# A change to a kernel

A Trainium2 kernel in raw Bass. Each change is traced through the code before it is run; then its result is given, and at the end why.

## The inputs

From the reference program:

~~~python
kernel_name = 'mk_audio_tower_d1_tok_audfeat256_c0a4a2'
~~~

The reference program's inputs, by name, type and shape:

~~~text
x: float32 [128, 1000, 16]
L0_tok_W: float32 [256, 256]
L0_tok_b: float32 [256]
L0_tok_gamma: float32 [256]
L0_tok_beta: float32 [256]
L0_attn_Wq: float32 [256, 256]
L0_attn_bq: float32 [256]
L0_attn_Wk: float32 [256, 256]
L0_attn_bk: float32 [256]
L0_attn_Wv: float32 [256, 256]
L0_attn_bv: float32 [256]
L0_attn_scale: float32 [1]
L0_ffn_router_w1: float32 [256, 128]
L0_ffn_router_b1: float32 [128]
L0_ffn_router_w2: float32 [128, 6]
L0_ffn_router_b2: float32 [6]
L0_ffn_expert_w1: float32 [6, 256, 256]
L0_ffn_expert_b1: float32 [6, 256]
L0_ffn_expert_w2: float32 [6, 256, 256]
L0_ffn_expert_b2: float32 [6, 256]
L0_ffn_expert_w3: float32 [6, 256, 256]
L0_ffn_expert_b3: float32 [6, 256]
~~~

## The kernel

This version passes the check below. Parts that the changes do not touch are left out, as marked.

~~~python
from contextlib import ExitStack
import numpy as np
import concourse.bass as bass
from concourse import mybir
F32 = mybir.dt.float32
F32R = mybir.dt.float32r
BF16 = mybir.dt.bfloat16
I32 = mybir.dt.int32
U32 = mybir.dt.uint32
ALU = mybir.AluOpType
ACT = mybir.ActivationFunctionType
AX_X = mybir.AxisListType.X
P = 128
BATCH, SEQ, FEAT = 128, 1000, 16
PATCH, STRIDE = 16, 8
TOK = (SEQ - PATCH) // STRIDE + 1
ROWS_X = SEQ * FEAT // P
D = 256
DC = D // P
NE, TOPK = 6, 2
E8 = 8
EPS = 1e-5
GB = 4
G = BATCH // GB
GT = GB * TOK
NTOK = BATCH * TOK
DEPTH = 5
RING = 3
SENT = 4
TILE = 512
TB = TILE // P
REGION = NTOK + TILE
NT = (NTOK * TOPK + NE * (TILE - 1)) // TILE
REC = D + E8 + 1
SLOTS = 4
WSLOTS = 2
AHEAD = 2
NCHUNK = NE * 3 * DC
assert NCHUNK == G + DEPTH - 1
SMALL = 2 * DC + D + E8
LN1_N, AV_N, TOPK_N, POS_N = 25, 14, 25, 4
ADDED = 16 * TB
SPARE = NT - NTOK * TOPK // TILE
LAST = 3
LAST_SLOT = (G - LAST) % SENT
FIRST_SENT = 16 * GB * TOPK * len(range(LAST_SLOT, G - LAST, SENT))
ALL_SENT = FIRST_SENT + 16 * GB * TOPK * LAST
ROWS_AT, NEEDS_AT, EXPERTS_AT, ADDS_AT = 12, 17, 19, 20
def wait(eng, sem, value):
    if value <= 0:
        return
    eng.wait_ge(sem, value)
def wait_apart(eng, sem, value, passed):
    eng.wait_ge(sem, value)
    eng.sem_inc(passed, 1)
def audio_tower(nc, x, tok_w, tok_b, tok_gamma, tok_beta, wq, bq, wk, bk, wv, bv, scale,
                rw1, rb1, rw2, rb2, eweights, esmall, out):
    with ExitStack() as ctx:
        def sb(name, shape, dt=F32):
            return ctx.enter_context(nc.sbuf_tensor(name, shape, dt))
        def sem(name):
            return ctx.enter_context(nc.semaphore(name))
        banks = [ctx.enter_context(nc.psum_tensor(f"bank{i}", [P, 512], F32)) for i in range(8)]
        rows_dram = nc.dram_tensor("expert_rows", [NE * REGION + SPARE * TILE, REC], F32, kind="Internal").ap()
        split_dram = nc.dram_tensor("split_weights", [NCHUNK, P, 2 * D], F32, kind="Internal").ap()
        ident = sb("ident", [P, P])
        before = sb("before", [P, P], BF16)
        ones = sb("ones", [P, P], BF16)
# ... lines 69 to 72 left out
        rw2_sb = sb("rw2_sb", [P, NE])
        gamma_bc, beta_bc = sb("gamma_bc", [P, D]), sb("beta_bc", [P, D])
# ... lines 75 to 80 left out
        neghalf = sb("neghalf", [P, GB])
        tokid = sb("tokid", [P, GB])
        pad_rows = sb("pad_rows", [P, TB, REC])
        h = sb("h", [P, RING, GB, D])
        rec = sb("rec", [P, SENT, GB, REC])
        stats = sb("stats", [P, 3, GB, 6])
        mv = sb("mv", [P, 3, GB, 2])
        vareps = sb("vareps", [P, 3, GB])
        rstd = sb("rstd", [P, 3, GB])
        nmr = sb("nmr", [P, 2, GB])
        negmax, rinv = sb("negmax", [P, GB]), sb("rinv", [P, GB])
        logits, lshift, pexp, pn, mx = (sb(n, [P, GB, E8]) for n in ("logits", "lshift", "pexp", "pn", "mx"))
# ... lines 93 to 99 left out
        picked = sb("picked", [P, GB * E8], BF16)
# ... lines 101 to 124 left out
        with ExitStack() as part_a:
            def sba(name, shape, dt=F32):
                return part_a.enter_context(nc.sbuf_tensor(name, shape, dt))
# ... lines 128 to 153 left out
        S = {n: sem(n) for n in (
# ... lines 155 to 159 left out
            "txT_ps", "tx_act", "tx_lo", "h1_ps", "h1_v", "h1_split", "h2_ps", "h2_v", "h2_split",
            "tail_kept", "y_ps", "y_dve", "y_gated", "dve_passed", "pool_passed", "sp_passed", "first_loaded")}
        x_loaded = [sem(f"x_loaded{i}") for i in range(RING)]
        h2_stored = [sem(f"h2_stored{i}") for i in range(RING)]
        scattered = [sem(f"scattered{i}") for i in range(SENT)]
        raw_loaded = [sem(f"raw_loaded{i}") for i in range(RING)]
        w_stored = [sem(f"w_stored{i}") for i in range(RING)]
# ... lines 167 to 170 left out
        N_TOK = 16 * 3
        N_CONST = 16 * 13
        def uses(slot, ring):
            return (G - slot + ring - 1) // ring
        def pipeline(step):
            def straight(it):
                def group_of(s):
                    g = it - s
                    return (g, g % RING, g // RING) if 0 <= g < G else None
                step(it, group_of)
            for it in range(G + DEPTH - 1):
                straight(it)
        def write_pads(eng, experts):
            eng.wait_ge(S["table"], 1)
            for e in experts:
                at = eng.value_load(pad_at[0:1, e:e + 1], min_val=0, max_val=NE * REGION)
                eng.dma_start(rows_dram[bass.ds(at, TILE), :].rearrange("(p j) n -> p (j n)", p=P),
                              pad_rows[:].rearrange("p j n -> p (j n)")).then_inc(S["pads_written"], 16)
        def slot_of(it, group_of):
            return it % RING, it // RING
        def bank_read(eng, *uses):
            for s, g, count in uses:
                if 0 <= g < G:
                    eng.wait_ge(s, count)
                    return
        def fetched(slot, rnd):
            return (rnd * (SLOTS // WSLOTS) + slot // WSLOTS + 1) * 16
        def landed(t, slot, rnd):
            return (rnd * (SLOTS // 2) + slot // 2 + 1) * ADDED if t >= 0 else 0
        def tiles(step):
            for t in range(NT + 1):
                step(t, t % SLOTS, t // SLOTS)
        block = ctx.enter_context(nc.Block())
        @block.sync
        def _(sp):
            def const(dst, src):
                sp.dma_start(dst, src).then_inc(S["const_loaded"], 16)
            def load_x(g, slot):
                wait(sp, S["xT_low"], g - RING + 1)
                sp.dma_start(x_in[:, slot, :], x[:, bass.ds(g * (GB * ROWS_X), GB * ROWS_X)]
                             ).then_inc(x_loaded[slot], 16)
            def load_chunk(n, slot, rnd):
                wait(sp, S["w_low"], n - RING + 1)
                sp.dma_start(raw_w[:, slot, :], eweights[bass.ds(n, 1), :, :].rearrange("o p n -> (o p) n")
                             ).then_inc(raw_loaded[slot], 16)
# ... lines 216 to 226 left out
            def spare_rows():
                for i in range(2):
                    sp.dma_start(out[NTOK + i * TILE:NTOK + (i + 1) * TILE, :].rearrange("(p j) n -> p j n", p=P),
                                 pad_rows[:, :, 0:D]).then_inc(S["dummy_cleared"], 16)
                for i in range(SPARE):
                    at = NE * REGION + i * TILE
                    src = pad_rows[:] if i % 2 == 0 else xg[:, 0, :, :]
                    sp.dma_start(rows_dram[at:at + TILE, :].rearrange("(p j) n -> p (j n)", p=P),
                                 src.rearrange("p j n -> p (j n)")).then_inc(S["dummy_cleared"], 16)
            sp.wait_ge(S["pool_const"], 18)
            def step(it, group_of):
# ... lines 238 to 253 left out
                if G - 1 <= it < G - 1 + AHEAD:
                    slot = it - (G - 1)
                    for i in range(RING):
                        sp.wait_ge(w_stored[i], 16 * (3 * DC // RING))
                    sp.dma_start(w_sb[slot][:].rearrange("p a c b n -> p (a c) (b n)").bitcast(F32),
                                 split_dram[0:3 * DC, :, :].rearrange("q p n -> p q n")).then_inc(S["first_loaded"], 16)
                    sp.dma_start(small[:, slot, :], esmall[0, :, :]).then_inc(S["first_loaded"], 16)
                if group_of(2):
                    g, slot, rnd = group_of(2)
                    sp.wait_ge(S["av"], g * AV_N + 1 + GB)
                    sp.dma_start(out[bass.ds(g * GT, GT), :].rearrange("(b p) n -> p b n", p=TOK),
                                 h[0:TOK, slot, :, :]).then_inc(h2_stored[slot], 16)
            pipeline(step)
            def expert_of(t):
                return sp.value_load(exp_tab[0:1, bass.ds(t, 1)], min_val=0, max_val=NE - 1)
            def load_layers(t, layers):
                expert = expert_of(t)
                fresh = sp.value_load(wload_tab[0:1, bass.ds(t, 1)], min_val=0, max_val=1)
                for n in layers:
                    sp.dma_start(w_sb[t % WSLOTS][:, n, :, :, :].rearrange("p c b n -> p c (b n)").bitcast(F32),
                                 split_dram[bass.ds(expert * (3 * DC) + n * DC, DC), :, :].rearrange("q p n -> p q n"),
                                 cond=fresh != 0).then_inc(w_loaded[t % WSLOTS][n], 16)
            def load_small(t):
                expert = expert_of(t)
                fresh = sp.value_load(load_tab[0:1, bass.ds(t, 1)], min_val=0, max_val=1)
                sp.dma_start(small[:, t % SLOTS, :], esmall[bass.ds(expert, 1), :, :].rearrange("o p n -> (o p) n"),
                             cond=fresh != 0).then_inc(small_loaded[t % SLOTS], 16)
            def row_of(t):
                return sp.value_load(row_tab[0:1, bass.ds(t, 1)], min_val=0, max_val=NE * REGION + (SPARE - 1) * TILE)
            def load_rows(slot, row):
                sp.dma_start(xg[:, slot, :, :].rearrange("p j n -> p (j n)"),
                             rows_dram[bass.ds(row, TILE), :].rearrange("(p j) n -> p (j n)", p=P)
                             ).then_inc(rows_loaded[slot], 16)
            def first_tile_rows(t):
                row = row_of(t)
                sp.wait_ge(S["table"], NEEDS_AT)
                need = sp.value_load(need_tab[0:1, t:t + 1], min_val=FIRST_SENT, max_val=ALL_SENT)
                wait_apart(sp, scattered[LAST_SLOT], need, S["sp_passed"])
                load_rows(t, row)
# ... lines 293 to 311 left out
            def next_rows(t):
                if t < NT:
                    wait_apart(sp, S["txT_ps"], (t - SLOTS + 1) * 2, S["sp_passed"])
                    wait_apart(sp, S["tail_kept"], (t - SLOTS + 1) * 2, S["sp_passed"])
                    load_rows(t % SLOTS, row_of(t))
# ... lines 317 to 334 left out
        def _(pool):
# ... lines 336 to 367 left out
            def inverse_std(which, ready, g):
                pool.tensor_scalar(vareps[0:TOK, which, :], mv[0:TOK, which, :, 1], EPS, None,
                                   ALU.add).then_inc(ready, 1)
                pool.wait_ge(ready, g * 2 + 1)
                pool.tensor_tensor(rstd[0:TOK, which, :], vareps[0:TOK, which, :], neghalf[0:TOK, :],
                                   ALU.pow).then_inc(ready, 1)
            def scatter(g, pieces):
                slot = g % SENT
                sent = scattered[slot if g < G - LAST else LAST_SLOT]
                for n in pieces:
                    if g == G - 1 and n == GB * TOPK - 1:
                        pool.wait_ge(S["pads_written"], 16 * NE)
                    j, k = divmod(n, TOPK)
                    pool.indirect_dma_start(
                        rows_dram, bass.IndirectOffsetOnAxis(ap=row_i[0:TOK, slot, j, k:k + 1], axis=0),
                        rec[0:TOK, slot, j, :], None).then_inc(sent, 16)
            def step(it, group_of):
                x0, x2, x4, x5 = (group_of(s) for s in (0, 2, 4, 5))
                if x0:
                    g, slot, rnd = x0
                    wait_apart(pool, S["ln1"], g * LN1_N + 2 * GB, S["pool_passed"])
                    inverse_std(0, S["rstd1"], g)
                if x5:
                    scatter(x5[0], range(3, 6))
                if x0:
                    g, slot, rnd = x0
                    wait(pool, S["xn1_ready"], g * GB)
                    wait_apart(pool, S["ln1"], g * LN1_N + 6 * GB, S["pool_passed"])
                    inverse_std(1, S["rstd2"], g)
                if x5:
                    scatter(x5[0], range(6, 8))
                if x2:
                    g, slot, rnd = x2
                    wait(pool, S["xn2_ready"], g * GB)
                    wait_apart(pool, S["av"], g * AV_N + 1 + 3 * GB, S["pool_passed"])
                    inverse_std(2, S["rstd3"], g)
                if x4:
                    g, slot, rnd = x4
                    pool.wait_ge(S["pos"], (g + 1) * POS_N)
                    pool.wait_ge(S["topk"], (g + 1) * TOPK_N)
                    wait_apart(pool, S["xn2_ready"], (g + 1) * GB, S["pool_passed"])
                    scatter(g, range(3 if g < G - 1 else GB * TOPK))
            pipeline(step)
            for i in range(RING):
                pool.wait_ge(h2_stored[i], 16 * uses(i, RING))
            pool.wait_ge(S["dummy_cleared"], 16 * (2 + SPARE))
            pool.wait_ge(S["table"], ADDS_AT)
            def add_tile(t, slot, rnd):
                if t == 0:
                    return
                s = (slot - 1) % SLOTS
                ys = (slot - 1) % 2
                if t in (2, 3):
                    pool.wait_ge(y_added[1 - ys], ADDED)
                elif t > 3:
                    at = pool.value_load(add_tab[0:1, bass.ds(t - 1, 1)], min_val=ADDED, max_val=NT * ADDED)
                    pool.wait_ge(y_added[1 - ys], at)
                wait_apart(pool, S["y_gated"], t * TB, S["pool_passed"])
                for j in range(TB):
                    pool.indirect_dma_start(
                        out, bass.IndirectOffsetOnAxis(ap=tail[:, s, j, E8:].bitcast(I32), axis=0),
                        yo[:, ys, j, :], None, compute_op=ALU.add).then_inc(y_added[ys], 16)
            tiles(add_tile)
        @block.tensor
        def _(pe):
            pe.wait_ge(S["pool_const"], 20)
            def product(bank, lhs, rhs, first, last):
                for n, (a, b) in enumerate(((0, 0), (0, 1), (1, 0))):
                    mm = pe.matmul(bank, lhs[a], rhs[b], start=(first and n == 0), stop=(last and n == 2))
                return mm
# ... lines 438 to 464 left out
            def step(it, group_of):
# ... lines 466 to 475 left out
                if x2:
                    g, slot, rnd = x2
                    pe.wait_ge(S["q_sb"], g * 2 + 2)
                    bank_read(pe, (S["topk"], it - 4, (it - 4) * TOPK_N + 1), (S["probs_ready"], it - 3, (it - 3) * GB + GB))
                    for j in range(GB):
                        for c in range(DC):
                            mm = pe.matmul(banks[5][0:TOK, j * TOK:(j + 1) * TOK], qT[:, c, j * TOK:(j + 1) * TOK],
# ... lines 483 to 503 left out
                if x3:
                    g, slot, rnd = x3
                    for c in range(DC):
                        if c == 0:
                            bank_read(pe, (S["xn2T_sb"], it - 4, (it - 4) * 2 + 1))
                        else:
                            bank_read(pe, (S["pT_sb"], it - 3, it - 2), (S["pos"], it - 5, (it - 5) * POS_N + 1),
                                      (S["xn2T_sb"], it - 4, (it - 4) * 2 + 2))
                        for j in range(GB):
                            pe.wait_ge(S["xn2_ready"], g * GB + j + 1)
                            mm = pe.transpose(banks[3 + c][:, j * TOK:(j + 1) * TOK],
                                              rec[0:TOK, g % SENT, j, c * P:(c + 1) * P], ident[0:TOK, 0:TOK])
# ... lines 516 to 518 left out
                if x1:
                    g, slot, rnd = x1
                    pe.wait_ge(S["xn1T_sb"], g * 4 + 4)
                    pe.wait_ge(S["xn1T_low"], g * 2 + 2)
                    bank_read(pe, (S["q_sb"], it - 2, (it - 2) * 2 + 1))
                    for m in range(DC):
                        for c in range(DC):
                            mm = product(banks[m][:, 0:GT], [proj["q"][:, b, c, m * P:(m + 1) * P] for b in range(2)],
                                         [xn1T_hi[:, c, :], xn1T_lo[:, c, :]], c == 0, c == DC - 1)
                        mm.then_inc(S["q_ps"], 1)
                if x4:
                    g, slot, rnd = x4
                    pe.wait_ge(S["topk"], g * TOPK_N + 18)
                    bank_read(pe, (S["xn2T_sb"], it - 3, (it - 3) * 2 + 2), (S["pT_sb"], it - 3, it - 2),
                              (S["pos"], it - 5, (it - 5) * POS_N + 1))
                    W = GB * E8
                    pe.matmul(banks[4][0:TOK, 0:W], before[0:TOK, 0:TOK], picked[0:TOK, :], start=True, stop=False,
                              skip_group_check=True)
                    for k in range(1, GB):
                        pe.matmul(banks[4][0:TOK, k * E8:W], ones[0:TOK, 0:TOK], picked[0:TOK, 0:W - k * E8],
                                  start=False, stop=False, skip_group_check=True)
                    for k in range(GB):
                        mm = pe.matmul(banks[4][0:TOK, W:W + E8], ones[0:TOK, 0:TOK], picked[0:TOK, k * E8:(k + 1) * E8],
                                       start=False, stop=(k == GB - 1), skip_group_check=True)
                    mm.then_inc(S["pos_ps"], 1)
                if x2:
                    g, slot, rnd = x2
                    bank_read(pe, (S["pos"], it - 4, (it - 4) * POS_N + 1), (S["xn2T_sb"], it - 3, (it - 3) * 2 + 2),
                              (S["pT_sb"], it - 3, it - 2))
                    for j in range(GB):
                        pe.wait_ge(S["probs_ready"], g * GB + j + 1)
                        mm = pe.transpose(banks[4][0:TOK + 1, j * TOK:(j + 1) * TOK], probs[0:TOK, j, :],
                                          ident[0:TOK, 0:TOK])
                    mm.then_inc(S["pT_ps"], 1)
                if x3:
                    g, slot, rnd = x3
                    pe.wait_ge(S["xn2T_sb"], g * 2 + 2)
                    bank_read(pe, (S["probs_ready"], it - 2, (it - 2) * GB + GB), (S["topk"], it - 4, (it - 4) * TOPK_N + 1))
                    for c in range(DC):
                        mm = pe.matmul(banks[5][:, 0:GT], rw1_sb[:, c, :], xn2T[:, c, :],
                                       start=(c == 0), stop=(c == DC - 1))
                    mm.then_inc(S["rh_ps"], 1)
                if x2:
                    g, slot, rnd = x2
                    pe.wait_ge(S["pT_sb"], g + 1)
                    pe.wait_ge(S["v_ready"], g * 2 + 2)
                    if it == 2:
# ... lines 566 to 574 left out
                if x3:
                    g, slot, rnd = x3
                    pe.wait_ge(S["rh_sb"], g + 1)
                    for j in range(GB):
                        mm = pe.matmul(banks[5][0:TOK, j * E8:j * E8 + NE], rhT[:, j * TOK:(j + 1) * TOK], rw2_sb[:],
                                       start=True, stop=True)
                    mm.then_inc(S["logits_ps"], 1)
                if x1:
# ... lines 583 to 594 left out
            def turn(t, slot, rnd):
                pe.wait_ge(rows_loaded[slot], rnd * 16 + 16)
                for c in range(DC):
                    wait(pe, S["tx_act"], t * 4 - 3 + c)
                    for j in range(TB):
                        mm = pe.transpose(banks[c][:, j * P:(j + 1) * P], xg[:, slot, j, c * P:(c + 1) * P], ident[:])
                    mm.then_inc(S["txT_ps"], 1)
            def layer(slot, n, bank, hi, lo, read, count, done):
                w = w_sb[slot % WSLOTS]
                for m in range(DC):
                    wait(pe, read, count + m)
                    for c in range(DC):
                        for p, (wh, act) in enumerate(((0, hi), (0, lo), (1, hi))):
                            mm = pe.matmul(banks[bank + m][:], w[:, n, c, wh, m * P:(m + 1) * P], act[:, c, :],
                                           start=(c == 0 and p == 0), stop=(c == DC - 1 and p == 2))
                    mm.then_inc(done, 1)
# ... lines 611 to 640 left out
        def _(act):
            def const(dst, src):
                act.dma_start(dst, src).then_inc(S["const_loaded"], 16)
# ... lines 644 to 650 left out
            def high_halves(n):
                act.activation(proj[n][:, 0, :, :], proj_raw[n][:], ACT.Identity).then_inc(S["proj_high"], 1)
            def high_bias(n):
                for r in (0, 32):
                    act.activation(bias_row[n][r:r + 1, :], bias_raw[n][r:r + 1, :], ACT.Identity
                                   ).then_inc(S["proj_high"], 1)
# ... lines 657 to 660 left out
            def step(it, group_of):
# ... lines 662 to 677 left out
                if x1:
# ... lines 679 to 684 left out
                    for c in range(DC):
                        act.wait_ge(S["xn1T_sb"], g * 4 + 1 + c)
                        act.activation(xn1T_hi[:, c, :], xn1T[:, g % 2, c, :], ACT.Identity).then_inc(S["xn1T_sb"], 1)
                if x3:
                    g, slot, rnd = x3
                    act.wait_ge(S["av"], (g + 1) * AV_N)
                    act.wait_ge(S["rstd3"], g * 2 + 2)
                    wait(act, scattered[g % SENT], g // SENT * (16 * GB * TOPK))
                    for j in range(GB):
                        act.activation(rec[0:TOK, g % SENT, j, 0:D], h[0:TOK, slot, j, :], ACT.Identity,
                                       bias=nmr[0:TOK, 1, j:j + 1], scale=rstd[0:TOK, 2, j:j + 1]
                                       ).then_inc(S["xn2_ready"], 1)
                if x2:
                    g, slot, rnd = x2
                    act.wait_ge(S["score_max"], g + 1)
                    for j in range(GB):
                        act.activation(probs[0:TOK, j, 0:TOK], banks[5][0:TOK, j * TOK:(j + 1) * TOK], ACT.Exp,
                                       bias=negmax[0:TOK, j:j + 1], accum_out=probs[0:TOK, j, TOK:TOK + 1]
                                       ).then_inc(S["probs_ready"], 1)
                if x3:
                    g, slot, rnd = x3
# ... lines 706 to 729 left out
                act.wait_ge(raw_loaded[slot_it], rnd_it * 16 + 16)
                wait(act, w_stored[slot_it], rnd_it * 16)
                act.activation(half_w[:, slot_it, 0, :], raw_w[:, slot_it, :], ACT.Identity).then_inc(S["w_high"], 1)
                if x0:
                    g, slot, rnd = x0
                    act.wait_ge(S["ln1"], (g + 1) * LN1_N)
                    act.wait_ge(S["rstd2"], g * 2 + 2)
                    wait(act, S["xn1T_ps"], g * 2)
                    for j in range(GB):
                        act.activation(xn1[0:TOK, j, :], h[0:TOK, slot, j, :], ACT.Identity,
                                       bias=nmr[0:TOK, 0, j:j + 1], scale=rstd[0:TOK, 1, j:j + 1]
                                       ).then_inc(S["xn1_ready"], 1)
                if x1:
                    g, slot, rnd = x1
                    for pair in range(2):
                        act.wait_ge(S["v_ps"], g * 2 + pair + 1)
                        act.activation(v_sb[0:TOK, 2 * pair:2 * pair + 2, :],
                                       banks[6 + pair][0:TOK, :].rearrange("p (b n) -> p b n", b=2),
                                       ACT.Identity).then_inc(S["v_ready"], 1)
            pipeline(step)
            write_pads(act, range(NE))
            def read_rows(t):
                for c in range(DC):
                    act.wait_ge(S["txT_ps"], t * 2 + c + 1)
                    if c == 0:
                        wait(act, S["tx_lo"], t * 2)
                    act.activation(xv[:, c, :], banks[c][:], ACT.Identity).then_inc(S["tx_act"], 1)
                for c in range(DC):
                    act.wait_ge(S["tx_act"], t * 4 + 1 + c)
                    act.activation(x_hi[:, c, :], xv[:, c, :], ACT.Identity).then_inc(S["tx_act"], 1)
# ... lines 760 to 785 left out
        def _(v):
            def low_halves(n, high):
                v.wait_ge(S["proj_high"], high)
                v.tensor_tensor(proj[n][:, 1, :, :], proj_raw[n][:], proj[n][:, 0, :, :].bitcast(F32),
                                ALU.subtract).then_inc(S["proj_low"], 1)
            def low_bias(n, high):
                v.wait_ge(S["proj_high"], high)
                v.tensor_tensor(bias_row[n][32:33, :], bias_raw[n][32:33, :], bias_row[n][32:33, :].bitcast(F32),
                                ALU.subtract).then_inc(S["proj_low"], 1)
# ... lines 795 to 798 left out
            R = slice(0, TOK)
            def embedded(j):
                return banks[6 + j // 2][R, (j % 2) * D:(j % 2 + 1) * D]
            def statistics(which, src, s, at, g):
                for j in range(GB):
                    if which == 0:
                        v.wait_ge(S["tok_ps"], g * 2 + j // 2 + 1)
                    else:
                        v.wait_ge(s, at - GB + 1 + j)
                    v.bn_stats(stats[R, which, j, :], src(j)).then_inc(s, 1)
                for j in range(GB):
                    wait_apart(v, s, at + 1 + j, S["dve_passed"])
                    v.bn_aggr(mv[R, which, j, :], stats[R, which, j, :]).then_inc(s, 1)
            def fold():
# ... lines 813 to 836 left out
                v.wait_ge(S["folded"], 2)
                v.tensor_tensor(score_col[:], key_bias[:], banks[3][:, 0:DC], ALU.subtract).then_inc(S["folded"], 1)
            def step(it, group_of):
                x0, x1, x2, x3, x4 = (group_of(s) for s in range(DEPTH))
                if x0:
                    g, slot, rnd = x0
                    v.wait_ge(S["xT_high"], g + 1)
                    v.tensor_tensor(xT_lo[:], x_in[:, slot, :], xT_hi[:].bitcast(F32), ALU.subtract
                                    ).then_inc(S["xT_low"], 1)
                if x3:
                    g, slot, rnd = x3
                    v.wait_ge(S["rstd3"], g * 2 + 2)
                    v.scalar_tensor_tensor(out=nmr[R, 1, :], in0=mv[R, 2, :, 0], scalar=-1.0, in1=rstd[R, 2, :],
                                           op0=ALU.mult, op1=ALU.mult).then_inc(S["av"], 1)
                if x2:
                    g, slot, rnd = x2
                    v.wait_ge(S["scores_ps"], g + 1)
                    v.tensor_reduce(negmax[R, :], banks[5][R, 0:GT].rearrange("p (b k) -> p b k", b=GB), AX_X, ALU.max,
                                    negate=True).then_inc(S["score_max"], 1)
                if x1:
                    g, slot, rnd = x1
# ... lines 858 to 866 left out
                if it == 0:
# ... lines 868 to 871 left out
                    v.wait_ge(S["proj_high"], 5)
                    v.tensor_tensor(proj["q"][:, 1, :, :], qk_raw[:], proj["q"][:, 0, :, :].bitcast(F32),
                                    ALU.subtract).then_inc(S["proj_low"], 1)
                if x4:
                    gates(*x4)
                if x4:
                    g, slot, rnd = x4
                    at = g * POS_N
                    v.wait_ge(S["pos_ps"], g + 1)
                    wait(v, S["pos"], at)
                    carry = place[R, (slot - 1) % RING, GB, :]
                    v.tensor_tensor(place[R, slot, :, :],
                                    banks[4][R, 0:(GB + 1) * E8].rearrange("p (b e) -> p b e", e=E8),
                                    carry.unsqueeze(1).to_broadcast([TOK, GB + 1, E8]), ALU.add).then_inc(S["pos"], 1)
                if x4 and x4[0] == G - LAST - 1:
                    seen = place[0:1, x4[1], GB, :]
                    v.wait_ge(S["pos"], x4[0] * POS_N + 1)
                    v.tensor_copy(t_seen[:], seen)
                    v.tensor_tensor(t_more[:, 0:NE - 1], seen[:, 1:NE], seen[:, 0:NE - 1], ALU.subtract
                                    ).then_inc(S["seen"], 1)
                if x0:
                    g, slot, rnd = x0
                    at = g * LN1_N
                    v.wait_ge(S["rstd1"], g * 2 + 2)
                    for j in range(GB):
                        v.scalar_tensor_tensor(out=y[R, j, :], in0=embedded(j), scalar=mv[R, 0, j, 0:1],
                                               in1=gamma_bc[R, :], op0=ALU.subtract, op1=ALU.mult).then_inc(S["ln1"], 1)
                    wait(v, h2_stored[slot], rnd * 16)
                    wait(v, S["xn2_ready"], (g - RING + 1) * GB)
                    for j in range(GB):
                        v.wait_ge(S["ln1"], at + 2 * GB + 1 + j)
                        v.scalar_tensor_tensor(out=h[R, slot, j, :], in0=y[R, j, :], scalar=rstd[R, 0, j:j + 1],
                                               in1=beta_bc[R, :], op0=ALU.mult, op1=ALU.add).then_inc(S["ln1"], 1)
                if x0:
                    g, slot, rnd = x0
                    statistics(1, lambda j: h[R, slot, j, :], S["ln1"], g * LN1_N + 4 * GB, g)
                if x4:
                    g, slot, rnd = x4
                    at = g * POS_N
                    v.wait_ge(S["pos"], at + 1)
                    v.tensor_tensor(placed[R, :, :, :], onehot[R, :, :, :],
                                    place[R, slot, 0:GB, :].unsqueeze(2).to_broadcast([TOK, GB, TOPK, E8]),
                                    ALU.mult).then_inc(S["pos"], 1)
                    v.wait_ge(S["pos"], at + 2)
                    v.tensor_reduce(rowf[R, :, :], placed[R, :, :, :], AX_X, ALU.add).then_inc(S["pos"], 1)
                    v.wait_ge(S["pos"], at + 3)
                    wait(v, scattered[g % SENT], g // SENT * (16 * GB * TOPK))
                    v.tensor_copy(row_i[R, g % SENT, :, :], rowf[R, :, :]).then_inc(S["pos"], 1)
                if x2:
                    g, slot, rnd = x2
# ... lines 922 to 927 left out
                if x0:
                    g, slot, rnd = x0
                    v.wait_ge(S["rstd2"], g * 2 + 2)
                    v.scalar_tensor_tensor(out=nmr[R, 0, :], in0=mv[R, 1, :, 0], scalar=-1.0, in1=rstd[R, 1, :],
                                           op0=ALU.mult, op1=ALU.mult).then_inc(S["ln1"], 1)
                if x2:
                    g, slot, rnd = x2
                    at = g * AV_N
                    v.wait_ge(S["av"], at + 1)
                    for j in range(GB):
                        v.wait_ge(S["av_ps"], g * 2 + j // 2 + 1)
                        v.scalar_tensor_tensor(out=h[R, slot, j, :],
                                               in0=banks[1 + j // 2][R, (j % 2) * D:(j % 2 + 1) * D],
                                               scalar=rinv[R, j:j + 1], in1=h[R, slot, j, :],
                                               op0=ALU.mult, op1=ALU.add).then_inc(S["av"], 1)
                    statistics(2, lambda j: h[R, slot, j, :], S["av"], at + 1 + GB, g)
                if x3:
                    shifted_logits(*x3)
            def group(col):
                return col.unsqueeze(2).to_broadcast([TOK, GB, E8])
            def shifted_logits(g, slot, rnd):
                s = S["topk"]
                at = g * TOPK_N
                v.wait_ge(S["logits_ps"], g + 1)
                v.tensor_tensor(logits[R, :, 0:NE], banks[5][R, 0:GB * E8].rearrange("p (b e) -> p b e", e=E8)[:, :, 0:NE],
                                rb2_bc[R, :].unsqueeze(1).to_broadcast([TOK, GB, NE]), ALU.add).then_inc(s, 1)
                v.wait_ge(s, at + 1)
                v.tensor_reduce(lmax[R, :], logits[R, :, :], AX_X, ALU.max).then_inc(s, 1)
                v.wait_ge(s, at + 2)
                v.tensor_tensor(lshift[R, :, :], logits[R, :, :], group(lmax[R, :]), ALU.subtract).then_inc(s, 1)
            def top_two(g, slot, rnd):
                s = S["topk"]
                at = g * TOPK_N
                v.wait_ge(S["gate_exp"], g * 2 + 1)
                v.tensor_reduce(psums[R, :], pexp[R, :, :], AX_X, ALU.add).then_inc(s, 1)
                v.wait_ge(s, at + 4)
                v.reciprocal(pinv[R, :], psums[R, :]).then_inc(s, 1)
                v.wait_ge(s, at + 5)
                v.tensor_tensor(pn[R, :, :], pexp[R, :, :], group(pinv[R, :]), ALU.mult).then_inc(s, 1)
                wait_apart(v, s, at + 6, S["dve_passed"])
                for j in range(GB):
                    v.max(mx[R, j, :], pn[R, j, :]).then_inc(s, 1)
                for j in range(GB):
                    wait_apart(v, s, at + 7 + j, S["dve_passed"])
                    v.max_index(mxi[R, j, :], mx[R, j, :], pn[R, j, :]).then_inc(s, 1)
                v.tensor_tensor(gap[R, :], mx[R, :, 1], mx[R, :, 0], ALU.subtract).then_inc(s, 1)
                v.wait_ge(s, at + 14)
                v.tensor_copy(choice[R, :, :], mxi[R, :, 0:TOPK]).then_inc(s, 1)
                v.wait_ge(s, at + 16)
                v.tensor_tensor(onehot[R, :, :, :],
                                iota8[R, :].unsqueeze(1).unsqueeze(1).to_broadcast([TOK, GB, TOPK, E8]),
                                choice[R, :, :].unsqueeze(3).to_broadcast([TOK, GB, TOPK, E8]),
                                ALU.is_equal).then_inc(s, 1)
                v.wait_ge(s, at + 17)
                v.tensor_tensor(picked[R, :].rearrange("p (b e) -> p b e", e=E8), onehot[R, :, 0, :],
                                onehot[R, :, 1, :], ALU.add).then_inc(s, 1)
            def gates(g, slot, rnd):
                s = S["topk"]
                at = g * TOPK_N
                v.wait_ge(S["gate_exp"], g * 2 + 2)
                v.tensor_scalar(gden[R, :], gexp[R, :], 1.0, None, ALU.add).then_inc(s, 1)
                v.wait_ge(s, at + 19)
                v.reciprocal(gate2[R, :, 0], gden[R, :]).then_inc(s, 1)
                v.wait_ge(s, at + 20)
                v.tensor_tensor(gate2[R, :, 1], gexp[R, :], gate2[R, :, 0], ALU.mult).then_inc(s, 1)
                v.wait_ge(s, at + 21)
                v.tensor_tensor(gated[R, :, :, :], onehot[R, :, :, :],
                                gate2[R, :, :].unsqueeze(3).to_broadcast([TOK, GB, TOPK, E8]), ALU.mult).then_inc(s, 1)
                v.wait_ge(s, at + 22)
                v.tensor_tensor(rec[R, g % SENT, :, D:D + E8], gated[R, :, 0, :], gated[R, :, 1, :], ALU.add
                                ).then_inc(s, 1)
                v.tensor_copy(rec[R, g % SENT, :, D + E8:REC].bitcast(I32), tokid[R, :].unsqueeze(2)).then_inc(s, 1)
                v.tensor_scalar(tokid[R, :], tokid[R, :], float(GT), None, ALU.add).then_inc(s, 1)
# ... lines 1001 to 1003 left out
            def made(ins):
                ins.then_inc(s, 1)
                n[0] += 1
                v.wait_ge(s, n[0])
# ... lines 1008 to 1053 left out
            def split_low(lo, val, hi, ready):
                v.tensor_tensor(lo, val, hi.bitcast(F32), ALU.subtract).then_inc(ready, 1)
            def rows_low(t, slot, rnd):
                wait(v, y_added[slot % 2], landed(t - SLOTS, slot, rnd - 1))
                v.wait_ge(S["txT_ps"], t * 2 + 2)
                v.tensor_copy(tail[:, slot, :, 0:E8], xg[:, slot, :, D:D + E8]).then_inc(S["tail_kept"], 1)
                v.tensor_copy(tail[:, slot, :, E8:].bitcast(I32), xg[:, slot, :, D + E8:REC].bitcast(I32)
                              ).then_inc(S["tail_kept"], 1)
                for c in range(DC):
                    v.wait_ge(S["tx_act"], t * 4 + 3 + c)
                    split_low(x_lo[:, c, :], xv[:, c, :], x_hi[:, c, :], S["tx_lo"])
            def split(t, val, hi, lo, made_by, s):
                for m in range(DC):
                    v.wait_ge(made_by, t * 2 + m + 1)
                    v.tensor_copy(hi[:, m, :], val[:, m, :]).then_inc(s, 1)
                    v.wait_ge(s, t * 4 + 2 * m + 1)
                    split_low(lo[:, m, :], val[:, m, :], hi[:, m, :], s)
# ... lines 1071 to 1096 left out
def kernel(**inputs):
# ... lines 1098 to 1100 left out
    def columns(v):
        return np.moveaxis(v.reshape(*v.shape[:-1], DC, P), -1, -2)
# ... lines 1103 to 1119 left out
    for name, v in arrays.items():
        v = np.ascontiguousarray(v)
        feeds[f"in_{name}"] = v
        args.append(nc.dram_tensor(f"in_{name}", v.shape, mybir.dt.from_np(v.dtype), kind="ExternalInput").ap())
    out = nc.dram_tensor("out", [NTOK + 2 * TILE, D], F32, kind="ExternalOutput").ap()
# ... lines 1125 to 1128 left out
~~~

## The check

Each version is built for the chip and then run in the instruction-level simulator with its race detector on. The run must end, and the outputs must be finite and agree with the reference within bounds. A version can fail by a data race, a semaphore race, a deadlock, NaN or inf, wrong values, a read of memory that it has not written, or a refusal by the build. The simulator fills memory that was never written with NaN and refuses most reads of bytes that still belong to an earlier tile.

## Change 1, to the kernel above

~~~diff
--- before.py
+++ after.py
@@ -27,6 +27,7 @@
 DEPTH = 5
 RING = 3
 SENT = 4
+KEPT = 4
 TILE = 512
 TB = TILE // P
 REGION = NTOK + TILE
@@ -81,7 +82,7 @@
         neghalf = sb("neghalf", [P, GB])
         tokid = sb("tokid", [P, GB])
         pad_rows = sb("pad_rows", [P, TB, REC])
-        h = sb("h", [P, RING, GB, D])
+        h = sb("h", [P, KEPT, GB, D])
         rec = sb("rec", [P, SENT, GB, REC])
         stats = sb("stats", [P, 3, GB, 6])
         mv = sb("mv", [P, 3, GB, 2])
@@ -160,7 +161,7 @@
             "txT_ps", "tx_act", "tx_lo", "h1_ps", "h1_v", "h1_split", "h2_ps", "h2_v", "h2_split",
             "tail_kept", "y_ps", "y_dve", "y_gated", "dve_passed", "pool_passed", "sp_passed", "first_loaded")}
         x_loaded = [sem(f"x_loaded{i}") for i in range(RING)]
-        h2_stored = [sem(f"h2_stored{i}") for i in range(RING)]
+        h2_stored = [sem(f"h2_stored{i}") for i in range(KEPT)]
         scattered = [sem(f"scattered{i}") for i in range(SENT)]
         raw_loaded = [sem(f"raw_loaded{i}") for i in range(RING)]
         w_stored = [sem(f"w_stored{i}") for i in range(RING)]
@@ -262,7 +263,7 @@
                     g, slot, rnd = group_of(2)
                     sp.wait_ge(S["av"], g * AV_N + 1 + GB)
                     sp.dma_start(out[bass.ds(g * GT, GT), :].rearrange("(b p) n -> p b n", p=TOK),
-                                 h[0:TOK, slot, :, :]).then_inc(h2_stored[slot], 16)
+                                 h[0:TOK, g % KEPT, :, :]).then_inc(h2_stored[g % KEPT], 16)
             pipeline(step)
             def expert_of(t):
                 return sp.value_load(exp_tab[0:1, bass.ds(t, 1)], min_val=0, max_val=NE - 1)
@@ -388,7 +389,7 @@
                     wait_apart(pool, S["ln1"], g * LN1_N + 2 * GB, S["pool_passed"])
                     inverse_std(0, S["rstd1"], g)
                 if x5:
-                    scatter(x5[0], range(3, 6))
+                    scatter(x5[0], range(4, 6))
                 if x0:
                     g, slot, rnd = x0
                     wait(pool, S["xn1_ready"], g * GB)
@@ -406,10 +407,10 @@
                     pool.wait_ge(S["pos"], (g + 1) * POS_N)
                     pool.wait_ge(S["topk"], (g + 1) * TOPK_N)
                     wait_apart(pool, S["xn2_ready"], (g + 1) * GB, S["pool_passed"])
-                    scatter(g, range(3 if g < G - 1 else GB * TOPK))
+                    scatter(g, range(4 if g < G - 1 else GB * TOPK))
             pipeline(step)
-            for i in range(RING):
-                pool.wait_ge(h2_stored[i], 16 * uses(i, RING))
+            for i in range(KEPT):
+                pool.wait_ge(h2_stored[i], 16 * uses(i, KEPT))
             pool.wait_ge(S["dummy_cleared"], 16 * (2 + SPARE))
             pool.wait_ge(S["table"], ADDS_AT)
             def add_tile(t, slot, rnd):
@@ -476,7 +477,7 @@
                 if x2:
                     g, slot, rnd = x2
                     pe.wait_ge(S["q_sb"], g * 2 + 2)
-                    bank_read(pe, (S["topk"], it - 4, (it - 4) * TOPK_N + 1), (S["probs_ready"], it - 3, (it - 3) * GB + GB))
+                    bank_read(pe, (S["rh_sb"], it - 4, it - 3), (S["probs_ready"], it - 3, (it - 3) * GB + GB))
                     for j in range(GB):
                         for c in range(DC):
                             mm = pe.matmul(banks[5][0:TOK, j * TOK:(j + 1) * TOK], qT[:, c, j * TOK:(j + 1) * TOK],
@@ -505,10 +506,9 @@
                     g, slot, rnd = x3
                     for c in range(DC):
                         if c == 0:
-                            bank_read(pe, (S["xn2T_sb"], it - 4, (it - 4) * 2 + 1))
+                            bank_read(pe, (S["pos"], it - 5, (it - 5) * POS_N + 1), (S["xn2T_sb"], it - 4, (it - 4) * 2 + 1))
                         else:
-                            bank_read(pe, (S["pT_sb"], it - 3, it - 2), (S["pos"], it - 5, (it - 5) * POS_N + 1),
-                                      (S["xn2T_sb"], it - 4, (it - 4) * 2 + 2))
+                            bank_read(pe, (S["pT_sb"], it - 3, it - 2), (S["xn2T_sb"], it - 4, (it - 4) * 2 + 2))
                         for j in range(GB):
                             pe.wait_ge(S["xn2_ready"], g * GB + j + 1)
                             mm = pe.transpose(banks[3 + c][:, j * TOK:(j + 1) * TOK],
@@ -520,7 +520,7 @@
                     g, slot, rnd = x1
                     pe.wait_ge(S["xn1T_sb"], g * 4 + 4)
                     pe.wait_ge(S["xn1T_low"], g * 2 + 2)
-                    bank_read(pe, (S["q_sb"], it - 2, (it - 2) * 2 + 1))
+                    bank_read(pe, (S["topk"], it - 4, (it - 4) * TOPK_N + 1), (S["q_sb"], it - 2, (it - 2) * 2 + 1))
                     for m in range(DC):
                         for c in range(DC):
                             mm = product(banks[m][:, 0:GT], [proj["q"][:, b, c, m * P:(m + 1) * P] for b in range(2)],
@@ -529,22 +529,20 @@
                 if x4:
                     g, slot, rnd = x4
                     pe.wait_ge(S["topk"], g * TOPK_N + 18)
-                    bank_read(pe, (S["xn2T_sb"], it - 3, (it - 3) * 2 + 2), (S["pT_sb"], it - 3, it - 2),
-                              (S["pos"], it - 5, (it - 5) * POS_N + 1))
+                    bank_read(pe, (S["xn2T_sb"], it - 3, (it - 3) * 2 + 1), (S["pos"], it - 5, (it - 5) * POS_N + 1))
                     W = GB * E8
-                    pe.matmul(banks[4][0:TOK, 0:W], before[0:TOK, 0:TOK], picked[0:TOK, :], start=True, stop=False,
+                    pe.matmul(banks[3][0:TOK, 0:W], before[0:TOK, 0:TOK], picked[0:TOK, :], start=True, stop=False,
                               skip_group_check=True)
                     for k in range(1, GB):
-                        pe.matmul(banks[4][0:TOK, k * E8:W], ones[0:TOK, 0:TOK], picked[0:TOK, 0:W - k * E8],
+                        pe.matmul(banks[3][0:TOK, k * E8:W], ones[0:TOK, 0:TOK], picked[0:TOK, 0:W - k * E8],
                                   start=False, stop=False, skip_group_check=True)
                     for k in range(GB):
-                        mm = pe.matmul(banks[4][0:TOK, W:W + E8], ones[0:TOK, 0:TOK], picked[0:TOK, k * E8:(k + 1) * E8],
+                        mm = pe.matmul(banks[3][0:TOK, W:W + E8], ones[0:TOK, 0:TOK], picked[0:TOK, k * E8:(k + 1) * E8],
                                        start=False, stop=(k == GB - 1), skip_group_check=True)
                     mm.then_inc(S["pos_ps"], 1)
                 if x2:
                     g, slot, rnd = x2
-                    bank_read(pe, (S["pos"], it - 4, (it - 4) * POS_N + 1), (S["xn2T_sb"], it - 3, (it - 3) * 2 + 2),
-                              (S["pT_sb"], it - 3, it - 2))
+                    bank_read(pe, (S["xn2T_sb"], it - 3, (it - 3) * 2 + 2), (S["pT_sb"], it - 3, it - 2))
                     for j in range(GB):
                         pe.wait_ge(S["probs_ready"], g * GB + j + 1)
                         mm = pe.transpose(banks[4][0:TOK + 1, j * TOK:(j + 1) * TOK], probs[0:TOK, j, :],
@@ -553,7 +551,7 @@
                 if x3:
                     g, slot, rnd = x3
                     pe.wait_ge(S["xn2T_sb"], g * 2 + 2)
-                    bank_read(pe, (S["probs_ready"], it - 2, (it - 2) * GB + GB), (S["topk"], it - 4, (it - 4) * TOPK_N + 1))
+                    bank_read(pe, (S["probs_ready"], it - 2, (it - 2) * GB + GB), (S["rh_sb"], it - 4, it - 3))
                     for c in range(DC):
                         mm = pe.matmul(banks[5][:, 0:GT], rw1_sb[:, c, :], xn2T[:, c, :],
                                        start=(c == 0), stop=(c == DC - 1))
@@ -575,8 +573,9 @@
                 if x3:
                     g, slot, rnd = x3
                     pe.wait_ge(S["rh_sb"], g + 1)
+                    bank_read(pe, (S["q_sb"], it - 1, (it - 1) * 2 + 1), (S["topk"], it - 4, (it - 4) * TOPK_N + 1))
                     for j in range(GB):
-                        mm = pe.matmul(banks[5][0:TOK, j * E8:j * E8 + NE], rhT[:, j * TOK:(j + 1) * TOK], rw2_sb[:],
+                        mm = pe.matmul(banks[0][0:TOK, j * E8:j * E8 + NE], rhT[:, j * TOK:(j + 1) * TOK], rw2_sb[:],
                                        start=True, stop=True)
                     mm.then_inc(S["logits_ps"], 1)
                 if x1:
@@ -691,7 +690,7 @@
                     act.wait_ge(S["rstd3"], g * 2 + 2)
                     wait(act, scattered[g % SENT], g // SENT * (16 * GB * TOPK))
                     for j in range(GB):
-                        act.activation(rec[0:TOK, g % SENT, j, 0:D], h[0:TOK, slot, j, :], ACT.Identity,
+                        act.activation(rec[0:TOK, g % SENT, j, 0:D], h[0:TOK, g % KEPT, j, :], ACT.Identity,
                                        bias=nmr[0:TOK, 1, j:j + 1], scale=rstd[0:TOK, 2, j:j + 1]
                                        ).then_inc(S["xn2_ready"], 1)
                 if x2:
@@ -736,7 +735,7 @@
                     act.wait_ge(S["rstd2"], g * 2 + 2)
                     wait(act, S["xn1T_ps"], g * 2)
                     for j in range(GB):
-                        act.activation(xn1[0:TOK, j, :], h[0:TOK, slot, j, :], ACT.Identity,
+                        act.activation(xn1[0:TOK, j, :], h[0:TOK, g % KEPT, j, :], ACT.Identity,
                                        bias=nmr[0:TOK, 0, j:j + 1], scale=rstd[0:TOK, 1, j:j + 1]
                                        ).then_inc(S["xn1_ready"], 1)
                 if x1:
@@ -843,6 +842,8 @@
                     v.wait_ge(S["xT_high"], g + 1)
                     v.tensor_tensor(xT_lo[:], x_in[:, slot, :], xT_hi[:].bitcast(F32), ALU.subtract
                                     ).then_inc(S["xT_low"], 1)
+                if x4:
+                    probabilities(*x4)
                 if x3:
                     g, slot, rnd = x3
                     v.wait_ge(S["rstd3"], g * 2 + 2)
@@ -872,6 +873,23 @@
                     v.wait_ge(S["proj_high"], 5)
                     v.tensor_tensor(proj["q"][:, 1, :, :], qk_raw[:], proj["q"][:, 0, :, :].bitcast(F32),
                                     ALU.subtract).then_inc(S["proj_low"], 1)
+                if x0:
+                    g, slot, rnd = x0
+                    at = g * LN1_N
+                    for j in range(GB):
+                        v.wait_ge(S["ln1"], at + GB + 1 + j)
+                        v.scalar_tensor_tensor(out=y[R, j, :], in0=embedded(j), scalar=mv[R, 0, j, 0:1],
+                                               in1=gamma_bc[R, :], op0=ALU.subtract, op1=ALU.mult).then_inc(S["ln1"], 1)
+                    wait(v, h2_stored[g % KEPT], g // KEPT * 16)
+                    wait(v, S["xn2_ready"], (g - KEPT + 1) * GB)
+                    v.wait_ge(S["rstd1"], g * 2 + 2)
+                    for j in range(GB):
+                        v.wait_ge(S["ln1"], at + 2 * GB + 1 + j)
+                        v.scalar_tensor_tensor(out=h[R, g % KEPT, j, :], in0=y[R, j, :], scalar=rstd[R, 0, j:j + 1],
+                                               in1=beta_bc[R, :], op0=ALU.mult, op1=ALU.add).then_inc(S["ln1"], 1)
+                if x0:
+                    g, slot, rnd = x0
+                    statistics(1, lambda j: h[R, g % KEPT, j, :], S["ln1"], g * LN1_N + 4 * GB, g)
                 if x4:
                     gates(*x4)
                 if x4:
@@ -881,7 +899,7 @@
                     wait(v, S["pos"], at)
                     carry = place[R, (slot - 1) % RING, GB, :]
                     v.tensor_tensor(place[R, slot, :, :],
-                                    banks[4][R, 0:(GB + 1) * E8].rearrange("p (b e) -> p b e", e=E8),
+                                    banks[3][R, 0:(GB + 1) * E8].rearrange("p (b e) -> p b e", e=E8),
                                     carry.unsqueeze(1).to_broadcast([TOK, GB + 1, E8]), ALU.add).then_inc(S["pos"], 1)
                 if x4 and x4[0] == G - LAST - 1:
                     seen = place[0:1, x4[1], GB, :]
@@ -889,25 +907,6 @@
                     v.tensor_copy(t_seen[:], seen)
                     v.tensor_tensor(t_more[:, 0:NE - 1], seen[:, 1:NE], seen[:, 0:NE - 1], ALU.subtract
                                     ).then_inc(S["seen"], 1)
-                if x0:
-                    g, slot, rnd = x0
-                    at = g * LN1_N
-                    v.wait_ge(S["rstd1"], g * 2 + 2)
-                    for j in range(GB):
-                        v.scalar_tensor_tensor(out=y[R, j, :], in0=embedded(j), scalar=mv[R, 0, j, 0:1],
-                                               in1=gamma_bc[R, :], op0=ALU.subtract, op1=ALU.mult).then_inc(S["ln1"], 1)
-                    wait(v, h2_stored[slot], rnd * 16)
-                    wait(v, S["xn2_ready"], (g - RING + 1) * GB)
-                    for j in range(GB):
-                        v.wait_ge(S["ln1"], at + 2 * GB + 1 + j)
-                        v.scalar_tensor_tensor(out=h[R, slot, j, :], in0=y[R, j, :], scalar=rstd[R, 0, j:j + 1],
-                                               in1=beta_bc[R, :], op0=ALU.mult, op1=ALU.add).then_inc(S["ln1"], 1)
-                if x0:
-                    g, slot, rnd = x0
-                    statistics(1, lambda j: h[R, slot, j, :], S["ln1"], g * LN1_N + 4 * GB, g)
-                if x4:
-                    g, slot, rnd = x4
-                    at = g * POS_N
                     v.wait_ge(S["pos"], at + 1)
                     v.tensor_tensor(placed[R, :, :, :], onehot[R, :, :, :],
                                     place[R, slot, 0:GB, :].unsqueeze(2).to_broadcast([TOK, GB, TOPK, E8]),
@@ -936,11 +935,11 @@
                     v.wait_ge(S["av"], at + 1)
                     for j in range(GB):
                         v.wait_ge(S["av_ps"], g * 2 + j // 2 + 1)
-                        v.scalar_tensor_tensor(out=h[R, slot, j, :],
+                        v.scalar_tensor_tensor(out=h[R, g % KEPT, j, :],
                                                in0=banks[1 + j // 2][R, (j % 2) * D:(j % 2 + 1) * D],
-                                               scalar=rinv[R, j:j + 1], in1=h[R, slot, j, :],
+                                               scalar=rinv[R, j:j + 1], in1=h[R, g % KEPT, j, :],
                                                op0=ALU.mult, op1=ALU.add).then_inc(S["av"], 1)
-                    statistics(2, lambda j: h[R, slot, j, :], S["av"], at + 1 + GB, g)
+                    statistics(2, lambda j: h[R, g % KEPT, j, :], S["av"], at + 1 + GB, g)
                 if x3:
                     shifted_logits(*x3)
             def group(col):
@@ -949,13 +948,13 @@
                 s = S["topk"]
                 at = g * TOPK_N
                 v.wait_ge(S["logits_ps"], g + 1)
-                v.tensor_tensor(logits[R, :, 0:NE], banks[5][R, 0:GB * E8].rearrange("p (b e) -> p b e", e=E8)[:, :, 0:NE],
+                v.tensor_tensor(logits[R, :, 0:NE], banks[0][R, 0:GB * E8].rearrange("p (b e) -> p b e", e=E8)[:, :, 0:NE],
                                 rb2_bc[R, :].unsqueeze(1).to_broadcast([TOK, GB, NE]), ALU.add).then_inc(s, 1)
                 v.wait_ge(s, at + 1)
                 v.tensor_reduce(lmax[R, :], logits[R, :, :], AX_X, ALU.max).then_inc(s, 1)
                 v.wait_ge(s, at + 2)
                 v.tensor_tensor(lshift[R, :, :], logits[R, :, :], group(lmax[R, :]), ALU.subtract).then_inc(s, 1)
-            def top_two(g, slot, rnd):
+            def probabilities(g, slot, rnd):
                 s = S["topk"]
                 at = g * TOPK_N
                 v.wait_ge(S["gate_exp"], g * 2 + 1)
@@ -967,6 +966,9 @@
                 wait_apart(v, s, at + 6, S["dve_passed"])
                 for j in range(GB):
                     v.max(mx[R, j, :], pn[R, j, :]).then_inc(s, 1)
+            def top_two(g, slot, rnd):
+                s = S["topk"]
+                at = g * TOPK_N
                 for j in range(GB):
                     wait_apart(v, s, at + 7 + j, S["dve_passed"])
                     v.max_index(mxi[R, j, :], mx[R, j, :], pn[R, j, :]).then_inc(s, 1)
~~~

### Trace

1. The hunks, in order.
- `KEPT = 4` is new. `h` becomes `[P, KEPT, GB, D]` and `h2_stored` gets four semaphores.
- SP: the store reads `h[.., g % KEPT]` and increments `h2_stored[g % KEPT]`.
- Pool: the scatter pieces split as 4, then 4..5, then 6..7. The final wait covers KEPT semaphores.
- PE scores (bank 5): waits on `rh_sb` instead of `topk`.
- PE xn2T transposes (banks 3, 4): the `pos` wait moves from c=1 to c=0.
- PE q (banks 0, 1): gains a `topk` wait.
- PE pos matmuls: move from bank 4 to bank 3. The pT transposes (bank 4) lose the `pos` wait.
- PE rh (bank 5): the fallback wait is `rh_sb`. PE logits move from bank 5 to bank 0 with a new `bank_read`.
- ACT: xn2 and xn1 read `h[.., g % KEPT]`.
- DVE: `probabilities` is split from `top_two` and called early. The x0 block (y, h, statistics 1) moves before `gates`. The pos read uses bank 3. The old x0 block and the header `if x4:` / `g, slot, rnd = x4` / `at = g * POS_N` are removed after the `seen` block. The av update uses `g % KEPT`, and the logits read uses bank 0.

2. Ring of h. Can group 4 overwrite slot 0 while group 0 is in use? The writer waits `h2_stored[0]` for `4 // 4 * 16 = 16` and `xn2_ready` for `(4 - 4 + 1) * 4 = 4`. These cover group 0's store and all four of its xn2 reads. For g=31, slot 3, the waits are 7*16 = 112 (groups 3..27) and 28*4 = 112 (groups 0..27). The final Pool wait is `uses(i, 4)` = 8 stores per slot. The growth is 4*256*4 = 4096 bytes per partition; the total cannot be formed from the printed allocations.

3. Scatter pieces. `range(4)`, `range(4, 6)` and `range(6, 8)` make 8 DMAs, or 128 increments per group. For g=31 all 8 go at x4, and x5 would need it=36, past the last trip, 35. No piece is sent twice.

4. Bank 5. At it=4, scores follow rh of group 0 (issued at it=3), and `rh_sb >= 1` covers that read. At it=3 the wait is `probs_ready >= 4`. At it=34, rh of group 31 has no scores in its own step, and `rh_sb >= 31` covers group 30. Closed by `(S["rh_sb"], it - 4, it - 3)`.

5. Banks 3 and 4. At it=5, the c=0 transpose follows pos of group 0 and waits `pos >= 1`, the count given by the read of `banks[3]`. The pos matmul at it=5 waits `xn2T_sb >= 2*2+1 = 5`, the bank 3 copy of group 2. At it=35 it takes `pos >= 30*4+1`. Bank 4 now alternates xn2T and pT; `pT_sb >= it-2` and `xn2T_sb >= (it-3)*2+2` separate them. In bank 3 the first pos matmul has `start=True`, which clears the written bits of the bank (the Trainium skill's PSUM page), so columns 32..39 are overwritten by the first later matmul and then added to.

6. Bank 0. Logits at it=4 wait `q_sb >= 3*2+1 = 7`, the m=0 read of group 3's q. The q product at it=5 waits `topk >= 1*25+1 = 26`, the read of group 1's logits issued at it=4. Other printed users in the pipeline are none; part of `step` is left out.

7. The moved x0 block. ln1 counts for a group: bn_stats 4, bn_aggr 4 (to 8), y to 12, h to 16, statistics 1 to 24, nmr 25. y waits `at + GB + 1 + j` = at+5+j, which is bn_aggr j. The h write waits `rstd1 >= g*2+2` before it reads `rstd[R, 0]`. The count stays LN1_N = 25.

8. The split of `top_two`. topk counts: 3 from shifted logits, then 4, 5, 6, maxima 7..10, indices 11..14, gap 15. `max_index` j waits at+7+j, so the split keeps the numbering. Does the early `gate_exp >= g*2+1` wait block DVE against ACT? The ACT lines that raise `gate_exp` and the call of `top_two` are left out, so this stays open.

9. The removed header. After the change the lines run:
`if x4 and x4[0] == G - LAST - 1:` followed by `seen = place[0:1, x4[1], GB, :]`, the wait, `v.tensor_copy(t_seen[:], seen)`, the `t_more` instruction, and then directly `v.wait_ge(S["pos"], at + 1)` at the same indentation. The hunk counts (25 old lines, 6 new) show that nothing stands between them. Which `if` governs `placed`, `rowf` and `row_i` now? The deleted `if x4:` governed them before. Now they belong to the `seen` condition, which holds only for group 32 - 3 - 1 = 28. The Python remains valid, and `at` and `slot` are still set by the x4 block above.

10. Counts of `pos` by hand. At it=4, x4 has g=0. DVE waits `pos_ps >= 1`, then adds into `place` and raises pos to 1. The `seen` condition is 0 == 28, false, so `placed`, `rowf` and `row_i` are not issued. pos stays at 1 instead of 4. These are the only printed increments of `pos`; POS_N = 4 matches exactly the four in the former code.

11. Who waits on it? Pool at it=4 executes `pool.wait_ge(S["pos"], (g + 1) * POS_N)`, which is pos >= 4, with pos at 1. DVE at it=5 has g=1 and executes `wait(v, S["pos"], at)` with at = 4 before its next `place` instruction, the next one that would raise pos. So pos cannot pass 1. DVE stops at the latest there, and Pool never scatters group 0.

12. Could anything else release it? Group 28, whose block still holds the three instructions, comes at it=32, far behind the blocked DVE wait. PE's `pos >= 1` at it=5 is met but raises nothing on `pos`. Pool cannot reach the x0 work of it=5 either, so `rstd1 >= 12` for group 5 is missing: DVE may already stop at its h write in it=5, before the pos wait. Either way the engines wait for ever.

13. Could a race or wrong value be met before this? The bank and h waits of steps 2 to 6 order every access through it=4. Uninitialised `row_i` would be read by the scatter, but the scatter sits behind the pos wait that never passes.

14. Weighing. The open points (space, place of `gate_exp` on ACT) are only possible, and the latter would also end as a hang. The lost guard leaves `pos` at 1 against waits for 4 on every schedule. The forecast is a deadlock around the fifth trip of the pipeline.

Verdict before the run: it deadlocks (chance of passing: 2 in 100).

### Result

The version deadlocked.

~~~text
DeadlockException: Deadlock detected!
simulate(): machine quiescent with 5 timeline(s) still parked — deadlock:
  Core 0: DVE waits for PL, PL waits for DVE.
  Core 0: DVE is stuck at I-28426 (EventSemaphore, just before kernel.py:888): rstd1 (Sem116) is 10 and must be >= 12. PL I-11160 (TensorScalarPtr, kernel.py:370) would add 1, but comes 11 instructions after I-11144, where PL is stuck; 53 more instructions would add to it.
  Core 0: PL is stuck at I-11144 (EventSemaphore, just before kernel.py:382): pos (Sem147) is 1 and must be >= 4. DVE I-28468 (TensorTensor, kernel.py:901) would add 1, but comes 25 instructions after I-28426, where DVE is stuck; 33 more instructions would add to it.
  Core 0: ACT is stuck at I-24172 (EventSemaphore, just before kernel.py:738): ln1 (Sem115) is 137 and must be >= 150. DVE I-28427 (TensorScalarPtr, kernel.py:888) would add 1, but comes 1 instruction after I-28426, where DVE is stuck; 662 more instructions would add to it.
  Core 0: SP is stuck at I-118 (EventSemaphore, just before kernel.py:252): w_low (Sem109) is 5 and must be >= 6. DVE I-28472 (TensorTensor, kernel.py:925) would add 1, but comes 27 instructions after I-28426, where DVE is stuck; 30 more instructions would add to it.
  Core 0: PE is stuck at I-14816 (EventSemaphore, just before kernel.py:474): av (Sem137) is 42 and must be >= 45. DVE I-28470 (Reciprocal, kernel.py:922) would add 1, but comes 26 instructions after I-28426, where DVE is stuck; 405 more instructions would add to it.
~~~

## Trying a fix

Steps 9 to 12 found it. Pool at line 382 needs `pos` 4 and sees 1, the stop of steps 10 and 11; DVE's `rstd1` of 10 against 12 is step 12's earlier stop. The three instructions need their own `if x4:` again.

~~~diff
--- before.py
+++ after.py
@@ -908,4 +908,5 @@
                     v.tensor_tensor(t_more[:, 0:NE - 1], seen[:, 1:NE], seen[:, 0:NE - 1], ALU.subtract
                                     ).then_inc(S["seen"], 1)
+                if x4:
                     v.wait_ge(S["pos"], at + 1)
                     v.tensor_tensor(placed[R, :, :, :], onehot[R, :, :, :],
~~~

Every group then raises `pos` four times, as `POS_N` requires; `g`, `slot` and `at` still hold the x4 values, since the x0 block now comes earlier. DVE had already passed `probabilities` for groups 0 and 1, so that early wait does not block there. Later trips, left-out users of bank 0 and the early `y` increments on `ln1` remain unproved. They are smaller risks than the certain loss now mended. Chance of passing: 87 in 100.

The patched version passed the check.

The patched version was not run on a chip. The patch cures the fault: `if x4:` again governs `placed`, `rowf` and `row_i` for every group, and nothing of the change is given up. `g`, `slot` and `at` need no new assignment. The run exercised the `ln1` increments and banks only with the whole change in place, so no hunk is proven alone.

## Why change 1 failed

The code sets the rule: a wait for `(g + 1) * POS_N` needs all four `pos` increments from each of the groups 0 to `g`. Before the change, a separate `if x4:` supplied the last three for each group, whatever the `seen` condition said. A chip would hang as well (not run), since the Trainium skill's page on debugging hangs lists unsatisfiable semaphore waits as a cause.

The trace in hindsight. The forecast was right. Step 9 decided it, and steps 10 and 11 gave the counts. Step 12 named the wait where DVE really parked as one of two possible stops; the message settles which.

Steps 2 and 8 left open the space for `h` and the early `gate_exp` wait, the latter resting on left-out ACT lines. The patched version keeps both edits, so neither fails the check.

To carry over. When a block is moved out from between two parts of another, check which `if` governs the lines left behind, then recount their semaphore increments for a group where the neighbouring condition is false.
